# A change to a kernel

A Trainium2 kernel in raw Bass. Each change is traced through the code before it is run; then its result is given, and at the end why.

## The inputs

From the reference program:

~~~python
kernel_name = 'mk_seq_preln_d1_jaxref_r8_60f580'
_drawn_inputs = setup_inputs
def setup_inputs(seed: int=0):
    np.random.seed(seed)
    _w = jnp.asarray
    def _L0_attn_setup():
        import jax, jax.numpy as jnp
        import numpy as np
        DIM = 128
        H = 16
        HD = DIM // H
        BS = 64
        SPARSITY = 0.95
        SCALE = HD ** (-0.5)
        key = jax.random.key(seed)
        k1, k2, k3 = jax.random.split(key, 3)
        B, N = (2, 256)
        x = jax.random.normal(k1, (B, N, DIM), jnp.float32)
        qkv_w = jax.random.normal(k2, (3 * DIM, DIM), jnp.float32) * DIM ** (-0.5)
        proj_w = jax.random.normal(k3, (DIM, DIM), jnp.float32) * DIM ** (-0.5)
        proj_b = jnp.zeros((DIM,), jnp.float32)
        return {'x': x, 'qkv_w': qkv_w, 'proj_w': proj_w, 'proj_b': proj_b}
    _L0_attn_in = _L0_attn_setup()
    def _L0_ffn_setup():
        import jax, jax.numpy as jnp
        import numpy as np
        B, S, D, H, E, K = (4, 256, 128, 512, 4, 2)
        key = jax.random.key(seed)
        ks = jax.random.split(key, 7)
        s1 = 1.0 / np.sqrt(D)
        s2 = 1.0 / np.sqrt(H)
        return {'x': jax.random.normal(ks[0], (B, S, D), jnp.float32), 'w1': jax.random.uniform(ks[1], (E, D, H), jnp.float32, -s1, s1), 'b1': jax.random.uniform(ks[2], (E, H), jnp.float32, -s1, s1), 'w2': jax.random.uniform(ks[3], (E, H, D), jnp.float32, -s2, s2), 'b2': jax.random.uniform(ks[4], (E, D), jnp.float32, -s2, s2), 'wr': jax.random.uniform(ks[5], (D, E), jnp.float32, -s1, s1), 'br': jax.random.uniform(ks[6], (E,), jnp.float32, -s1, s1)}
    _L0_ffn_in = _L0_ffn_setup()
    _d = {'L0_attn_x': _L0_attn_in['x'], 'L0_attn_qkv_w': _L0_attn_in['qkv_w'], 'L0_attn_proj_w': _L0_attn_in['proj_w'], 'L0_attn_proj_b': _L0_attn_in['proj_b'], 'L0_ffn_w1': _L0_ffn_in['w1'], 'L0_ffn_b1': _L0_ffn_in['b1'], 'L0_ffn_w2': _L0_ffn_in['w2'], 'L0_ffn_b2': _L0_ffn_in['b2'], 'L0_ffn_wr': _L0_ffn_in['wr'], 'L0_ffn_br': _L0_ffn_in['br']}
    _x0 = _d['L0_attn_x']
    _d['L0_attn_x'] = jax.random.normal(jax.random.fold_in(jax.random.key(seed), 1), (16, 512, 128), dtype=_x0.dtype)
    del _x0
    return _d
def setup_inputs(seed=0):
    import zlib
    import numpy as np
    out = dict(_drawn_inputs(seed))
    spreads = {'L0_attn_proj_b': (0.0, 0.1)}
    factors = {}
    for name, (base, spread) in spreads.items():
        noise = np.random.default_rng([zlib.crc32(name.encode()), seed]).standard_normal(out[name].shape)
        drawn = base * np.exp(spread * noise) if base else spread * noise
        out[name] = jnp.asarray(drawn.astype(out[name].dtype))
    for name, factor in factors.items():
        out[name] = (out[name] * factor).astype(out[name].dtype)
    return out
~~~

## The kernel

This version passes the check below. Parts that the changes do not touch are left out, as marked.

~~~python
from contextlib import ExitStack
import numpy as np
import concourse.bass as bass
from concourse import mybir
F32 = mybir.dt.float32
F32R = mybir.dt.float32r
BF16 = mybir.dt.bfloat16
U32 = mybir.dt.uint32
U16 = mybir.dt.uint16
ALU = mybir.AluOpType
ACT = mybir.ActivationFunctionType
AXX = mybir.AxisListType.X
# ... lines 13 to 16 left out
BS = 64
M = N // BS
# ... lines 19 to 27 left out
KEYS = 2 * BS
PLANES = 3
KP = HQ * HD * PLANES
LOW, HIGH, VALUE = range(3)
# ... lines 32 to 39 left out
        self.full, self.free, self.at = full, free, {}
    def next(self, *use):
        self.at[use] = len(self.at) + 1
# ... lines 43 to 49 left out
def layer(nc, x, wqkv_t, wproj_t, proj_b, w1, b1_t, w2, b2, wr, br, ident, head_sum,
          head_one, block_rank, row_mine, row_base, expert_before, expert_rows, own_block, head_mask,
          query_rows, key_rows, out):
    with ExitStack() as ctx:
# ... lines 54 to 57 left out
        def sem(name):
            return ctx.enter_context(nc.semaphore(name))
# ... lines 60 to 90 left out
        qhi, qlo = qpair[:, 0, :], qpair[:, 1, :]
        qdiag = [sb(f"qdiag{i}", [KP, QUADS, HQ, N // 2], F32R) for i in range(2)]
        stage = sb("stage", [P, M, 3, BS], F32R)
        keys = [sb(f"keys{i}", [KP, M, QUADS, KEYS], F32R) for i in range(2)]
        vals = [sb(f"vals{i}", [P, M, KEYS]) for i in range(2)]
        qsum = sb("qsum", [P, M])
        ksum = sb("ksum", [P, M])
# ... lines 98 to 105 left out
        index = [sb(f"index{i}", [P, 1], U32) for i in range(2)]
# ... lines 107 to 118 left out
        mv2 = sb("mv2", [P, T, 2])
        veps2 = sb("veps2", [P, T])
        rstd2 = sb("rstd2", [P, T])
# ... lines 122 to 126 left out
        level, before = sb("level", [P, T, E, E]), sb("before", [P, T, E, E])
        earlier = sb("earlier", [P, T, E, E])
# ... lines 129 to 151 left out
        qtab = [nc.dram_tensor(f"q_table{i}", [P * PLANES, N], F32, kind="Internal").ap() for i in range(2)]
        constant = nc.dram_tensor("constant", [E, D], F32, kind="Internal").ap()
        s_ps = [ps(f"s_ps{i}", [P, 2 * N]) for i in range(2)]
        o_ps = ps("o_ps", [P, HQ, P])
# ... lines 156 to 166 stand in the diff
        bank_a, bank_v, bank_y = (Bank(sem(f"{n}_full"), sem(f"{n}_free")) for n in "avy")
        banks = {"a": (bank_a, a_ps), "v": (bank_v, v_ps), "y": (bank_y, y_ps)}
        dve_set, bias_hidden, bias_mask, experts_added, w1_copied, w1_split = (
            sem(n) for n in ("dve_set", "bias_hidden", "bias_mask", "experts_added", "w1_copied", "w1_split"))
        constant_out = sem("constant_out")
        mean_done, rstd_done, xpb_done, xn_done, xnhi_done = (
            sem(n) for n in ("mean_done", "rstd_done", "xpb_done", "xn_done", "xnhi_done"))
        veps_done, qk_done, index_done = (sem(n) for n in ("veps_done", "qk_done", "index_done"))
        q_zeroed = [sem(f"q_zeroed{g}") for g in range(2)]
        q_placed = [sem(f"q_placed{g}") for g in range(2)]
        scored, blockmaxed, shifted, exped, weighted_done = (
            sem(n) for n in ("scored", "blockmaxed", "shifted", "exped", "weighted_done"))
        o_copied, o_turned, att_done, k_high = sem("o_copied"), sem("o_turned"), sem("att_done"), sem("k_high")
        mean2_done, rstd2_done, xn2_done, split_hi, split_lo = (
            sem(n) for n in ("mean2_done", "rstd2_done", "xn2_done", "split_hi", "split_lo"))
        logits_less, gexp_done, up_full, gelued = (
            sem(n) for n in ("logits_less", "gexp_done", "up_full", "gelued"))
        gate_done, gates_out, summed = sem("gate_done"), sem("gates_out"), sem("summed")
        gate_in = [sem(f"gate_in{i}") for i in range(NG)]
        dve_step, tie_most, tie_turned = sem("dve_step"), sem("tie_most"), sem("tie_turned")
# ... lines 187 to 193 left out
        def times(b, ring):
            return b // ring + 1
        first = [(idn, ident), (wqkv, wqkv_t), (projb, proj_b)]
        second = [(hsum, head_sum), (rank, block_rank), (mine_of, row_mine), (rbase, row_base), (wproj, wproj_t),
                  (hone[0:HH].bitcast(U16), head_one), (hone[P // 2:P // 2 + HH].bitcast(U16), head_one)]
        heavy = [(w1_landing, w1.rearrange("e d h -> d e h")), (w2s, w2.rearrange("e (c p) d -> p (e c) d", p=P))]
        third = [(b1s, b1_t), (b2s, b2),
                 (earlier, expert_before), (erows, expert_rows),
# ... lines 202 to 208 stand in the diff
            return dram[:, :].rearrange("(n q) (d t s) -> t (q d) n s", q=HQ, d=HD, s=BS)[plane]
        def channels_of(dram):
            return dram[:, :].rearrange("(n h) (d c) -> (h d) n c", n=M, d=HD)
        def values_of(dram):
            return dram[:, :].rearrange("(n h) (d t s) -> t (h d) n s", n=M, d=HD, s=BS)[VALUE]
        def heads_of(ap):
            return ap.rearrange("p (h o) -> p h o", o=1)
        def block_ap(ap):
            return ap.rearrange("p (m s) -> p m s", s=BS)
        def bank_of(*use):
            return next(of for of, _ in banks.values() if use in of.at)
        def home_of(*use):
            return next(place for place in banks.values() if use in place[0].at)
        def pair_at(u):
            return divmod(u // 2, T)
        def tensor(pe):
# ... lines 225 to 238 left out
            def project(b, part, bank="a"):
                of, dst = banks[bank]
                was, part_of = of.next(part, b), slice("qkv".index(part) * D, ("qkv".index(part) + 1) * D)
                if bank != "a":
                    pe.wait_ge(bank_a.free, bank_a.at["xnT", b])
                if was:
                    pe.wait_ge(of.free, was)
                exact(dst[:], wqkvhi[:, part_of], wqkvlo[:, part_of], xnhi[:], xnlo[:]).then_inc(of.full, 1)
# ... lines 247 to 252 left out
            def scores(b, m):
# ... lines 254 to 256 left out
                if m == 0:
                    pe.wait_ge(own_k_in[j], STACKED * times(b, 2))
                if m % HALF == 0:
                    pe.wait_ge(sel_k_in[j][m // HALF], STACKED * times(b, 2))
# ... lines 261 to 264 left out
                for g in range(QUADS):
                    queries = qdiag[m // HALF][:, g, :, m % HALF * BS:(m % HALF + 1) * BS]
                    ins = pe.matmul(s_ps[i][:, g * HQ * BS:(g + 1) * HQ * BS].rearrange("p (h s) -> p h s", s=BS), keys[j][:, m, g, :],
# ... lines 268 to 270 left out
            def values(b, m):
                of, dst = banks["y" if b < 2 else "v"]
                was = of.next("values", b, m)
# ... lines 274 to 280 stand in the diff
                was = bank_v.next("max", b, m)
                pe.wait_ge(blockmaxed, 2 * (b * M + m) + 2)
                pe.wait_ge(bank_v.free, was)
                for k in range(2):
                    ins = pe.transpose(v_ps[:, k * P // 2:(k + 1) * P // 2].bitcast(BF16), rmax[m % 2][:, k, :], idn16[:])
                ins.then_inc(bank_v.full, 1)
            def shift(b, m):
                i = m % 2
                pe.wait_ge(bank_v.free, bank_v.at["max", b, m])
                for h in range(HH):
                    for half in range(2):
                        r = slice(half * P // 2, (half + 1) * P // 2)
                        ins = pe.matmul(s_ps[i][:, half * N + h * BS:half * N + (h + 1) * BS], hone[r, h, :], nmax[i][r, :],
                                        start=False, stop=True, skip_group_check=True)
                ins.then_inc(shifted, 1)
            def weighted(b, m):
# ... lines 297 to 299 left out
                pe.wait_ge(of.free, of.at["values", b, m])
# ... lines 301 to 372 left out
            def c_gates(b):
# ... lines 374 to 376 left out
                pe.transpose(a_ps[0:E * T, 0:P], gate[:].rearrange("p e t -> p (e t)"), idn[:]).then_inc(bank_a.full, 1)
            def c_turn(b, bank="y"):
# ... lines 379 to 381 left out
                pe.wait_ge(summed, (E - 1) * (b + 1))
                for k in range(T):
                    ins = pe.transpose(dst[:, k * P:(k + 1) * P], yT[:, k * P:(k + 1) * P], idn[:])
# ... lines 385 to 391 stand in the diff
                    ins = pe.matmul(y_ps[0:E, 0:D], g1m[:, k // C, k % C, :], w2s[:, k, :], start=(k == 0), stop=(k == UPS - 1))
                ins.then_inc(bank_y.full, 1)
            def bias_sum():
                was = bank_y.next("bias_sum", 0)
                pe.wait_ge(bank_y.free, was)
                pe.wait_ge(dve_set, ONES4)
                pe.matmul(y_ps[0:E, 0:D], ones4[:], cexp, start=True, stop=True).then_inc(bank_y.full, 1)
            def bias_columns():
                pe.wait_ge(bank_y.free, bank_y.next("bias_columns", 0))
                pe.wait_ge(experts_added, 1)
                pe.transpose(y_ps[:, 0:E], mexp, idn[0:E, 0:E]).then_inc(bank_y.full, 1)
            def keep_busy(times):
                pe.wait_ge(sel_out[0], 16)
                pe.wait_ge(bank_y.free, len(bank_y.at))
                for _ in range(times):
                    pe.matmul(y_ps[:, 0:3 * D], wqkvhi[:, 0:D], wqkvhi[:], start=True, stop=True)
            def begin(b):
                scores(b, 0)
                if b >= 1:
                    values(b, 0)
            def early(b):
                for m in range(M):
# ... lines 414 to 417 left out
                    if m + 1 < M and u >= 1:
                        values(b, m + 1)
                    shift(b, m)
                    if u == 0:
                        values(b, m)
                        values(b, m + 1)
                    if u >= 4 and u % 2 == 0:
                        o_columns(*pair_at(u - 4), "y")
                    if u >= 5 and u % 2:
                        o_project(*pair_at(u - 5), "y")
                    if u >= 3 and u % 2:
# ... lines 429 to 437 stand in the diff
                    if b == 1 and m == 6:
                        c_route(0, range(T))
                weighted(b, M - 1)
            pe.wait_ge(weights_in, FIRST)
            a_columns(0)
            pe.wait_ge(dve_set, WQKV_LO)
            project(0, "k", "y")
            project(0, "v", "v")
            project(0, "q")
            pe.wait_ge(attention_in, SECOND)
            a_products(0)
            a_columns(1)
            project(1, "k", "y")
            project(1, "v", "v")
            project(1, "q")
            a_products(1)
            a_columns(2)
# ... lines 455 to 460 stand in the diff
            for k in range(UPS):
                c_up(0, k)
                if k == 0:
# ... lines 464 to 559 left out
            pe.transpose(a_ps[0:1, 0:P], tiemax[:], idn[:]).then_inc(tie_turned, 1)
        def vector(v):
            steps = 0
            def step(ins):
                nonlocal steps
                steps += 1
                ins.then_inc(dve_step, 1)
                return steps
            def mean(src, stat, into, done):
                for k in range(T):
                    ins = v.bn_stats(stat[:, k, :], src[:, k, :])
                v.wait_ge(dve_step, step(ins))
# ... lines 572 to 574 left out
            def rows(src, m_v, rs, dst, done):
                for k in range(T):
                    ins = v.tensor_scalar(dst[:, k, :], src[:, k, :], m_v[:, k, 0:1], rs[:, k:k + 1], ALU.subtract, ALU.mult)
                ins.then_inc(done, 1)
            def a_stats(b):
                v.wait_ge(x_in[b % NX], 16 * times(b, NX))
# ... lines 581 to 586 left out
            def a_columns(b):
                v.wait_ge(xnhi_done, b + 1)
                v.tensor_tensor(xnlo[:], a_ps[:], xnhi[:].bitcast(F32), ALU.subtract).then_inc(bank_a.free, 1)
            def a_q_sum(b):
                v.wait_ge(bank_a.full, bank_a.at["q", b])
                return step(v.tensor_reduce(qsum[:], block_ap(a_ps[:]), AXX, ALU.add))
            def a_q_parts(b):
                if b >= 1:
# ... lines 595 to 600 stand in the diff
                total = step(v.tensor_reduce(ksum[:], kview, AXX, ALU.add))
                v.tensor_tensor(stage[:, :, 0, :], kview, stage[:, :, 1, :].bitcast(F32), ALU.subtract).then_inc(bank_a.free, 1)
                return total
            def a_k(b, bank="a"):
                of, src = banks[bank]
                kview = block_ap(src[:])
# ... lines 607 to 609 left out
                v.tensor_copy(stage[:, :, 1, :], kview).then_inc(k_high, 1)
                total = step(v.tensor_reduce(ksum[:], kview, AXX, ALU.add))
                v.wait_ge(k_high, b + 1)
                v.tensor_tensor(stage[:, :, 0, :], kview, stage[:, :, 1, :].bitcast(F32), ALU.subtract).then_inc(of.free, 1)
                return total
            def a_qk(total):
                v.wait_ge(dve_step, total)
                v.tensor_tensor(qk[:], heads_of(qsum[:]).broadcast_to([P, M, M]),
                                ksum[:].rearrange("p (o n) -> p o n", o=1).broadcast_to([P, M, M]),
                                ALU.mult).then_inc(qk_done, 1)
            def a_select(b):
# ... lines 621 to 625 left out
                v.wait_ge(dve_step, step(v.tensor_reduce(cown[:], crow[:].rearrange("p m n -> p n m"), AXX, ALU.add)))
                v.wait_ge(dve_step, step(v.tensor_reduce(ctop[:], cown[:], AXX, ALU.max)))
                v.wait_ge(dve_step, step(v.tensor_tensor(cties[:], cown[:], ctop[:].broadcast_to([P, M]), ALU.is_ge)))
                tied = step(v.tensor_reduce(ties[:, b:b + 1], cties[:], AXX, ALU.add))
                v.wait_ge(dve_step, step(v.tensor_tensor(crank[:], cties[:], rank[:], ALU.mult)))
                v.wait_ge(dve_step, step(v.tensor_reduce(cbest[:], crank[:], AXX, ALU.max)))
                if b >= 2:
                    v.wait_ge(gathered, 16 * (b - 1))
                v.tensor_scalar(index[j][:], cbest[:], -float(H), rbase[:], ALU.mult, ALU.add).then_inc(index_done, 1)
                return tied
            def block_max(b, m):
                u = b * M + m
                for half in range(2):
                    v.wait_ge(scored, 2 * u + 1 + half)
                    if half == 0 and u >= 2:
                        v.wait_ge(bank_v.full, bank_v.at["max", (u - 2) // M, (u - 2) % M])
# ... lines 642 to 644 left out
            def row_max(b, m):
                u = b * M + m
                v.wait_ge(bank_v.full, bank_v.at["max", b, m])
                if u >= 2:
                    v.wait_ge(shifted, u - 1)
                v.tensor_reduce(nmax[m % 2][:].rearrange("h (b c) -> h b c", b=2),
                                v_ps[:, 0:P].bitcast(BF16).rearrange("h (b g c) -> h b c g", b=2, g=4), AXX, ALU.max,
                                negate=True).then_inc(bank_v.free, 1)
            def o_rows(b, pair):
                n, src = b * T + pair, o_ps[:].rearrange("p a c -> p (a c)")
                if n < EARLY:
                    of, src = home_of("rows", b, pair)
# ... lines 657 to 660 left out
                v.wait_ge(dve_step, step(v.reciprocal(heads_of(rden[:]), heads[:, :, HD:HD + 1])))
                if n >= 1:
                    was = ("att", (n - 1) // T, (n - 1) % T)
                    v.wait_ge(bank_of(*was).full, bank_of(*was).at[was])
                v.tensor_tensor(att[:], heads[:, :, 0:HD], heads_of(rden[:]).broadcast_to([P, H, HD]),
                                ALU.mult).then_inc(of.free if n < EARLY else att_done, 1)
            def o_project(b, pair):
                of, src = home_of("proj", b, pair)
                v.wait_ge(of.full, of.at["proj", b, pair])
                if pair == 0:
                    v.wait_ge(xpb_done, b + 1)
                    if b >= N2:
                        v.wait_ge(out_done[b % N2], 16 * times(b - N2, N2))
# ... lines 674 to 679 left out
            def c_rows(b):
                v.wait_ge(rstd2_done, b + 1)
# ... lines 682 to 693 left out
            def c_logits(b):
# ... lines 695 to 701 left out
                v.tensor_tensor(gexp[:], logit[:], lmax[:].rearrange("p (t o) -> p t o", o=1).broadcast_to([P, T, E]),
                                ALU.subtract).then_inc(logits_less, 1)
# ... lines 704 to 706 left out
                v.wait_ge(dve_step, step(v.tensor_tensor(before[:], before[:], level[:], ALU.max)))
                return step(v.tensor_reduce(beats[:], before[:], AXX, ALU.add))
            def c_gates(b, ranked):
                v.wait_ge(dve_step, ranked)
                v.wait_ge(gexp_done, b + 1)
                v.wait_ge(dve_step, step(v.scalar_tensor_tensor(gexp[:], beats[:], 2.0, gexp[:], ALU.is_lt, ALU.mult)))
                v.wait_ge(dve_step, step(v.tensor_reduce(gsum[:], gexp[:], AXX, ALU.add)))
                v.wait_ge(dve_step, step(v.reciprocal(gsum[:], gsum[:])))
# ... lines 715 to 718 left out
            def c_gates_turned(b):
# ... lines 720 to 722 left out
                v.tensor_copy(gateT[:], a_ps[0:E * T, 0:P]).then_inc(bank_a.free, 1)
            def c_gated(b, e):
                of, i = bank_of("down", b, e), (E * b + e) % NG
                src = next(s for bank, s in banks.values() if bank is of)
                v.wait_ge(of.full, of.at["down", b, e])
                v.wait_ge(gate_in[i], 16 * times(E * b + e, NG))
                if b == 0 and e == 0:
                    v.wait_ge(bank_y.free, bank_y.at["bias_columns", 0])
                if b >= 1 and e == 0:
                    last = bank_of("turned", b - 1)
                    v.wait_ge(last.full, last.at["turned", b - 1])
                dst = yT if e == 0 else gate_cols[i]
                v.scalar_tensor_tensor(dst[:], src[:], mT[:, e:e + 1], gate_cols[i][:], ALU.add, ALU.mult).then_inc(of.free, 1)
            def c_add(b):
                of, i = bank_of("turned", b), b % N2
                src = next(s for bank, s in banks.values() if bank is of)
                v.wait_ge(of.full, of.at["turned", b])
                rows = x2[i][:].rearrange("p t d -> p (t d)")
                v.tensor_tensor(rows, src[:], rows, ALU.add).then_inc(of.free, 1)
            def bias_masked():
                v.wait_ge(bias_hidden, 1)
                v.wait_ge(experts_in, THIRD)
                v.tensor_tensor(g1m[:], erows[:], g1[:].rearrange("p e (c o) -> p e c o", o=1).broadcast_to([P, E, C, E]),
                                ALU.mult).then_inc(bias_mask, 1)
            def bias_out():
                v.wait_ge(bank_y.full, bank_y.at["bias_out", 0])
                v.tensor_tensor(cexp, y_ps[0:E, 0:D], b2s, ALU.add).then_inc(bank_y.free, 1)
            def bias_sum():
                v.wait_ge(bank_y.full, bank_y.at["bias_sum", 0])
                v.tensor_tensor(mexp, y_ps[0:E, 0:D], cexp, ALU.subtract).then_inc(bank_y.free, 1)
                v.wait_ge(bank_y.free, bank_y.at["bias_sum", 0])
# ... lines 754 to 765 left out
            v.wait_ge(weights_in, FIRST)
            v.tensor_copy(wqkvhi[:], wqkv[:]).then_inc(dve_set, 1)
            v.wait_ge(dve_set, WQKV_HI)
            v.tensor_tensor(wqkvlo[:], wqkv[:], wqkvhi[:].bitcast(F32), ALU.subtract).then_inc(dve_set, 1)
# ... lines 770 to 775 left out
            a_q_parts(0)
            v.wait_ge(attention_in, SECOND)
# ... lines 778 to 783 left out
            total = max(total, a_q_sum(1))
            a_qk(total)
            a_q_parts(1)
# ... lines 787 to 789 left out
            bias_masked()
            block_max(0, 0)
            for b in range(2):
# ... lines 793 to 811 stand in the diff
                    if b == 1 and m == 4:
                        c_rows(0)
                    if b == 1 and m == 6:
# ... lines 815 to 830 left out
            for b in range(2, B):
                ahead = b + 1 < B
                for m in range(M):
# ... lines 834 to 846 left out
                    if ahead and m == 2:
                        q_total = a_q_sum(b + 1)
                        a_q_parts(b + 1)
                    if ahead and m == 3:
                        k_total = a_k_low(b + 1)
# ... lines 852 to 888 left out
            v.tensor_reduce(tiemax[:], ties[:], AXX, ALU.max).then_inc(tie_most, 1)
            v.wait_ge(tie_turned, 1)
            v.wait_ge(dve_step, step(v.tensor_reduce(tieall[:], a_ps[0:1, 0:P], AXX, ALU.max)))
            v.tensor_scalar(tieflag[:], tieall[:], 1.5, None, ALU.is_gt)
        def scalar(act):
            def a_columns(b):
# ... lines 895 to 897 left out
                act.copy(xnhi[:], a_ps[:]).then_inc(xnhi_done, 1)
            def a_v(b, bank="a"):
                of, src = banks[bank]
# ... lines 901 to 908 stand in the diff
                act.copy(stage[:, :, 1, :], block_ap(a_ps[:])).then_inc(k_high, 1)
            def values(b, m):
                u = b * M + m
                of, src = home_of("values", b, m)
                act.wait_ge(of.full, of.at["values", b, m])
                if u >= 3:
                    act.wait_ge(weighted_done, u - 2)
                act.copy(vaug[u % 3][:, :, 0:HD], src[:, 0:P].rearrange("p (h d) -> p h d", d=HD)).then_inc(of.free, 1)
# ... lines 917 to 923 left out
            def o_copy(b, pair):
                n = b * T + pair
                act.wait_ge(weighted_done, 2 * n + 2)
                if 1 <= n <= EARLY:
                    was = ("rows", (n - 1) // T, (n - 1) % T)
                    act.wait_ge(bank_of(*was).full, bank_of(*was).at[was])
                elif n >= 1:
                    act.wait_ge(o_turned, n - EARLY)
                act.copy(oT[:].rearrange("p a c -> p (a c)"), o_ps[:].rearrange("p a c -> p (a c)")).then_inc(o_copied, 1)
            def o_columns(b, pair):
                n = b * T + pair
                of, src = home_of("att", b, pair)
                act.wait_ge(of.full, of.at["att", b, pair])
                if n >= 1:
                    was = ("proj", (n - 1) // T, (n - 1) % T)
                    act.wait_ge(bank_of(*was).full, bank_of(*was).at[was])
                act.copy(attT[:], src[:, 0:P]).then_inc(of.free, 1)
            def c_columns(b):
# ... lines 942 to 946 left out
                act.copy(xn2T[:], a_ps[:]).then_inc(bank_a.free, 1)
# ... lines 948 to 965 left out
            act.wait_ge(experts_in, THIRD)
# ... lines 967 to 969 left out
            for b in range(2):
                for m in range(M):
                    u = b * M + m
                    if m + 1 < M and u >= 1:
                        values(b, m + 1)
                    shift_exp(b, m)
                    if u == 0:
                        values(b, m)
                        values(b, m + 1)
                    if m in (2, 4, 6):
# ... lines 980 to 988 stand in the diff
                o_copy(b, T - 1)
                if b == 0:
                    values(1, 0)
            o_columns(1, T - 2)
            c_logits(0)
            for k in range(UPS):
# ... lines 995 to 997 left out
                if k == 8:
                    act.wait_ge(bank_y.full, bank_y.at["bias_columns", 0])
                    act.copy(mT[:], y_ps[:, 0:E]).then_inc(bank_y.free, 1)
                if k == UP_SPREAD:
                    values(2, 0)
# ... lines 1003 to 1032 left out
        def pool(g):
            inverses = 0
            def inverse(b, m_v, ve, rs, mean_of, done):
                nonlocal inverses
                inverses += 1
                g.wait_ge(mean_of, b + 1)
                g.tensor_scalar(ve[:], m_v[:, :, 1], EPS, None, ALU.add).then_inc(veps_done, 1)
                g.wait_ge(veps_done, inverses)
                g.tensor_tensor(rs[:], ve[:], neg_half[:], ALU.pow).then_inc(done, 1)
# ... lines 1042 to 1046 left out
            def a_select(b):
# ... lines 1048 to 1053 left out
                g.indirect_dma_start(
                    out=selected[:], out_offset=None, in_=table[b][:, :],
                    in_offset=bass.IndirectOffsetOnAxis(ap=index[j][:, 0:1], axis=0)).then_inc(gathered, 16)
            def c_split(b):
                g.wait_ge(split_hi, b + 1)
# ... lines 1059 to 1065 stand in the diff
            def c_sum(b, e):
                of = bank_of("down", b, e)
                g.wait_ge(of.free, of.at["down", b, e])
                if e >= 2:
# ... lines 1070 to 1076 left out
            inverse(0, mv, veps, rstd, mean_done, rstd_done)
            inverse(1, mv, veps, rstd, mean_done, rstd_done)
            zero_q(1)
            g.wait_ge(weights_in, FIRST)
            a_rows(0)
            a_select(0)
            a_rows(1)
            inverse(2, mv, veps, rstd, mean_done, rstd_done)
# ... lines 1085 to 1092 stand in the diff
            split_w1(3)
            inverse(3, mv, veps, rstd, mean_done, rstd_done)
            inverse(1, mv2, veps2, rstd2, mean2_done, rstd2_done)
            for b in range(2, B):
                for m in range(M):
                    if b + 1 < B:
                        if m == 1:
                            a_rows(b + 1)
                        if m == stages[3] + 1:
# ... lines 1102 to 1107 left out
                if b + 2 < B:
                    inverse(b + 2, mv, veps, rstd, mean_done, rstd_done)
                inverse(b, mv2, veps2, rstd2, mean2_done, rstd2_done)
# ... lines 1111 to 1116 left out
        def sync(s):
            def load_x(b):
                i = b % NX
                if b >= NX:
                    of = bank_of("proj", b - NX, T - 1)
                    s.wait_ge(of.free, of.at["proj", b - NX, T - 1])
                s.dma_start(xs[i][:], x[b].rearrange("(t p) d -> p t d", p=P)).then_inc(x_in[i], 16)
# ... lines 1124 to 1137 stand in the diff
                    s.wait_ge(scored, 2 * M * (b - 1))
                for t in range(PLANES):
                    s.dma_start(keys[b % 2][t::PLANES, :, :, 0:BS].bitcast(F32).rearrange("p m g k -> p (m g) k"),
                                key_rows_of(table[b], STACK[t])).then_inc(own_k_in[b % 2], 16)
            def put_q(b):
# ... lines 1143 to 1147 left out
                s.dma_start(into[:, 0, :], qhi.bitcast(F32)).then_inc(q_out, 16)
                s.dma_start(into[:, 1:3, :], qpair[:].bitcast(F32)).then_inc(q_out, 16)
            def place_q(b, half):
                s.wait_ge(q_out, 2 * 16 * (b + 1))
# ... lines 1152 to 1172 left out
            def take_values(b):
                for half in range(2):
                    s.wait_ge(sel_out[half], 16 * (b + 1))
                if b >= 2:
                    of = bank_of("values", b - 2, M - 1)
                    s.wait_ge(of.full, of.at["values", b - 2, M - 1])
                s.dma_start(vals[b % 2][:, :, BS:], values_of(chosen[b])).then_inc(sel_v_in[b % 2], 16)
# ... lines 1180 to 1190 left out
            def take_gate(b, e):
                n = E * b + e
                s.wait_ge(gates_out, 16 * (b + 1))
                if n >= NG:
                    b_was, e_was = divmod(n - NG, E)
                    if e_was == 0:
                        of = bank_of("down", b_was, e_was)
# ... lines 1198 to 1202 left out
            load_x(0)
            load(first, weights_in)
            load_x(1)
# ... lines 1206 to 1212 stand in the diff
            load(third, experts_in)
# ... lines 1214 to 1220 stand in the diff
            take_own(1)
            put_selected(1)
# ... lines 1223 to 1234 stand in the diff
            s.wait_ge(experts_added, 1)
            s.dma_start(constant, mexp).then_inc(constant_out, 16)
            for b in range(1, B):
                if b >= 2 and b + 2 < B:
                    load_x(b + 2)
                if b >= 3:
                    store(b - 3)
# ... lines 1242 to 1248 stand in the diff
                    place_q(b + 1, 1)
                if b >= 1:
                    put_gates(b - 1)
# ... lines 1252 to 1260 left out
            for b in range(B - N2, B):
                s.wait_ge(out_done[b % N2], 16 * times(b, N2))
# ... lines 1263 to 1269 left out
        turn, g_x, g_out = sem("turn"), sem("g_x"), sem("g_out")
# ... lines 1271 to 1297 left out
        def general_tensor(pe):
# ... lines 1299 to 1306 left out
            for n, name in enumerate("qk"):
                part = slice(n * D, (n + 1) * D)
                pe.wait_ge(turn, begins[name,])
                exact(a_ps[:], wqkvhi[:, part], wqkvlo[:, part], xnhi[:], xnlo[:]).then_inc(turn, 1)
# ... lines 1311 to 1316 left out
            pe.matmul(a_ps[:, 0:M * M], hsum[:], qk[:].rearrange("p m n -> p (m n)"), start=True, stop=True).then_inc(turn, 1)
            pe.wait_ge(turn, begins["bias columns",])
            pe.transpose(a_ps[0:M * M, 0:P], ceq[:].rearrange("p m n -> p (m n)"), idn[:]).then_inc(turn, 1)
            for h in range(H):
                for k in range(T):
# ... lines 1322 to 1329 left out
                    pe.wait_ge(turn, begins["values", h, k])
# ... lines 1331 to 1334 left out
            for k in range(T):
                pe.wait_ge(turn, begins["att", k])
                pe.transpose(v_ps[:, 0:P], gatt[:, k, :], idn[:]).then_inc(turn, 1)
                pe.wait_ge(turn, begins["project", k])
# ... lines 1339 to 1359 left out
        def general_vector(v):
# ... lines 1361 to 1378 left out
            v.tensor_tensor(xnlo[:], a_ps[:], xnhi[:].bitcast(F32), ALU.subtract).then_inc(turn, 1)
            for name, total in (("q sum", qsum), ("k sum", ksum)):
                v.wait_ge(turn, begins[name,])
                v.tensor_reduce(total[:], block_ap(a_ps[:]), AXX, ALU.add).then_inc(turn, 1)
            v.wait_ge(turn, begins["qk",])
            v.tensor_tensor(qk[:], heads_of(qsum[:]).broadcast_to([P, M, M]),
                            ksum[:].rearrange("p (o n) -> p o n", o=1).broadcast_to([P, M, M]), ALU.mult).then_inc(turn, 1)
# ... lines 1386 to 1389 left out
            v.tensor_reduce(cmax[:], crow[:], AXX, ALU.max).then_inc(turn, 1)
# ... lines 1391 to 1397 left out
            v.tensor_copy(gbias, a_ps[0:M * M, 0:P]).then_inc(turn, 1)
            for h in range(H):
# ... lines 1400 to 1403 left out
                for k in range(T):
                    v.wait_ge(turn, begins["max", h, k])
                    v.tensor_reduce(gmax[:], s_ps[0][:, 0:N], AXX, ALU.max, negate=True).then_inc(turn, 1)
                    v.wait_ge(turn, begins["scale", h, k])
                    v.tensor_scalar(gmax[:], gmax[:], SCALE, None, ALU.mult).then_inc(turn, 1)
                    v.wait_ge(turn, begins["inverse", h, k])
# ... lines 1410 to 1423 left out
            v.tensor_reduce(lmax[:], logit[:], AXX, ALU.max).then_inc(turn, 1)
# ... lines 1425 to 1431 left out
            v.tensor_tensor(gexp[:], logit[:], lmax[:].rearrange("p (t o) -> p t o", o=1).broadcast_to([P, T, E]),
                            ALU.subtract).then_inc(turn, 1)
# ... lines 1434 to 1438 left out
            v.tensor_reduce(beats[:], before[:], AXX, ALU.add).then_inc(turn, 1)
# ... lines 1440 to 1442 left out
            v.tensor_reduce(gsum[:], gexp[:], AXX, ALU.add).then_inc(turn, 1)
# ... lines 1444 to 1448 left out
            for e in range(E):
                v.wait_ge(turn, begins["constant", e])
                for k in range(T):
                    ins = v.scalar_tensor_tensor(x2[0][:, k, :], gm[:, e * D:(e + 1) * D], gate[:, e, k:k + 1], x2[0][:, k, :],
                                                 ALU.mult, ALU.add)
                ins.then_inc(turn, 1)
            for e in range(E):
                v.wait_ge(turn, begins["add", e])
                for k in range(T):
                    ins = v.scalar_tensor_tensor(x2[0][:, k, :], y_ps[:, k * P:(k + 1) * P], gate[:, e, k:k + 1], x2[0][:, k, :],
# ... lines 1459 to 1485 left out
        def general_pool(g):
            def inverse(names, m_v, ve, rs):
                g.wait_ge(turn, begins[names[0],])
                g.tensor_scalar(ve[:], m_v[:, :, 1], EPS, None, ALU.add).then_inc(turn, 1)
                g.wait_ge(turn, begins[names[1],])
                g.tensor_tensor(rs[:], ve[:], neg_half[:], ALU.pow).then_inc(turn, 1)
# ... lines 1492 to 1561 left out
~~~

## The check

Each version is built for the chip and then run in the instruction-level simulator with its race detector on. The run must end, and the outputs must be finite and agree with the reference within bounds. A version can fail by a data race, a semaphore race, a deadlock, NaN or inf, wrong values, a read of memory that it has not written, or a refusal by the build. The simulator fills memory that was never written with NaN and refuses most reads of bytes that still belong to an earlier tile.

## Change 1, to the kernel above

~~~diff
--- before.py
+++ after.py
@@ -156,11 +156,13 @@
         v_ps = ps("v_ps", [P, N])
         a_ps = ps("a_ps", [P, N])
         y_ps = ps("y_ps", [P, N])
-        weights_in, attention_in, experts_in, heavy_in = (
-            sem(n) for n in ("weights_in", "attention_in", "experts_in", "heavy_in"))
+        weights_in, attention_in, experts_in, heavy_in, w2_in = (
+            sem(n) for n in ("weights_in", "attention_in", "experts_in", "heavy_in", "w2_in"))
         x_in = [sem(f"x_in{i}") for i in range(NX)]
         table_out, q_out = sem("table_out"), sem("q_out")
-        own_k_in, own_v_in, sel_v_in = ([sem(f"{n}{i}") for i in range(2)] for n in ("own_k_in", "own_v_in", "sel_v_in"))
+        q_high = sem("q_high")
+        own_k_in, sel_v_in = ([sem(f"{n}{i}") for i in range(2)] for n in ("own_k_in", "sel_v_in"))
+        v_staged = sem("v_staged")
         sel_k_in = [[sem(f"sel_k_in{i}{half}") for half in range(2)] for i in range(2)]
         gathered, sel_out = sem("gathered"), [sem(f"sel_out{half}") for half in range(2)]
         out_done = [sem(f"out_done{i}") for i in range(N2)]
@@ -202,7 +204,7 @@
                  (wrs, wr), (brs, br), (own, own_block),
                  (hmask, head_mask)]
         PLACED = HQ * 16
-        FIRST, SECOND, THIRD, HEAVY = 16 * len(first), 16 * len(second), 16 * len(third), 16 * len(heavy)
+        FIRST, SECOND, THIRD = 16 * len(first), 16 * len(second), 16 * len(third)
         STACKED = 16 * PLANES
         stages = (2, 3, 4, 5)
         def key_rows_of(dram, plane):
@@ -274,7 +276,8 @@
                 if was:
                     pe.wait_ge(of.free, was)
                 if m == 0:
-                    pe.wait_ge(own_v_in[b % 2], 16 * times(b, 2))
+                    own_of = bank_of("v", b)
+                    pe.wait_ge(own_of.free, own_of.at["v", b])
                     pe.wait_ge(sel_v_in[b % 2], 16 * times(b, 2))
                 pe.transpose(dst[:, 0:P], vals[b % 2][:, m, :], idn[:]).then_inc(of.full, 1)
             def row_max(b, m):
@@ -385,7 +388,7 @@
                 ins.then_inc(of.full, 1)
             def bias_out():
                 was = bank_y.next("bias_out", 0)
-                pe.wait_ge(heavy_in, HEAVY)
+                pe.wait_ge(w2_in, 16)
                 pe.wait_ge(bank_y.free, was)
                 pe.wait_ge(bias_mask, 1)
                 for k in range(UPS):
@@ -429,9 +432,9 @@
                         o_rows(*pair_at(u - 3), "v")
                     if m >= 1:
                         weighted(b, m - 1)
-                    if b == 0 and m in stages[:3]:
-                        project(2, "qkv"[stages.index(m)])
-                    if b == 0 and m == stages[3]:
+                    if b == 0 and m in (2, 4):
+                        project(2, "k" if m == 2 else "v")
+                    if b == 0 and m == 6:
                         a_products(2)
                     if b == 1 and m == 5:
                         c_columns(0)
@@ -455,6 +458,7 @@
             keep_busy(10)
             begin(0)
             pe.wait_ge(dve_set, IDN16)
+            project(2, "q")
             early(0)
             begin(1)
             early(1)
@@ -595,6 +599,15 @@
                     v.wait_ge(q_out, 2 * 16 * b)
                 v.wait_ge(dve_step, step(v.tensor_copy(qhi, a_ps[:])))
                 v.tensor_tensor(qlo, a_ps[:], qhi.bitcast(F32), ALU.subtract).then_inc(bank_a.free, 1)
+            def a_q_low(b):
+                v.wait_ge(q_high, 1)
+                v.tensor_tensor(qlo, a_ps[:], qhi.bitcast(F32), ALU.subtract).then_inc(bank_a.free, 1)
+            def a_k_sum(b):
+                v.wait_ge(bank_a.full, bank_a.at["k", b])
+                return step(v.tensor_reduce(ksum[:], block_ap(a_ps[:]), AXX, ALU.add))
+            def a_k_rest(b):
+                v.wait_ge(k_high, b + 1)
+                v.tensor_tensor(stage[:, :, 0, :], block_ap(a_ps[:]), stage[:, :, 1, :].bitcast(F32), ALU.subtract).then_inc(bank_a.free, 1)
             def a_k_low(b):
                 kview = block_ap(a_ps[:])
                 v.wait_ge(k_high, b + 1)
@@ -793,19 +806,22 @@
                 for m in range(M):
                     u = b * M + m
                     row_max(b, m)
+                    if u == 0:
+                        q_total = a_q_sum(2)
+                    if u == 2:
+                        a_q_low(2)
+                    if u == 3:
+                        k_total = a_k_sum(2)
+                    if u == 4:
+                        a_k_rest(2)
+                        a_qk(max(q_total, k_total))
                     if m + 1 < M:
                         block_max(b, m + 1)
                     if u >= 5 and u % 2:
                         o_project(*pair_at(u - 5))
                     if u >= 3 and u % 2:
                         o_rows(*pair_at(u - 3))
-                    if b == 0 and m == 2:
-                        q_total = a_q_sum(2)
-                        a_q_parts(2)
-                    if b == 0 and m == 3:
-                        k_total = a_k_low(2)
-                        a_qk(max(q_total, k_total))
-                    if b == 0 and m == 5:
+                    if b == 0 and m == 6:
                         tied = a_select(2)
                     if b == 1 and m == 3:
                         c_stats(0)
@@ -901,8 +917,15 @@
                 act.wait_ge(of.full, of.at["v", b])
                 if b >= 1:
                     act.wait_ge(table_out, 16 * b)
-                    act.wait_ge(own_v_in[(b - 1) % 2], 16 * times(b - 1, 2))
-                act.copy(stage[:, :, 2, :].bitcast(F32), block_ap(src[:])).then_inc(of.free, 1)
+                act.copy(stage[:, :, VALUE, :].bitcast(F32), block_ap(src[:])).then_inc(v_staged, 1)
+                if b >= 2:
+                    last = bank_of("values", b - 2, M - 1)
+                    act.wait_ge(last.full, last.at["values", b - 2, M - 1])
+                act.copy(vals[b % 2][:, :, 0:BS], block_ap(src[:])).then_inc(of.free, 1)
+            def a_q_high(b):
+                act.wait_ge(bank_a.full, bank_a.at["q", b])
+                act.wait_ge(q_out, 2 * 16 * b)
+                act.copy(qhi, a_ps[:]).then_inc(q_high, 1)
             def a_k_high(b):
                 act.wait_ge(bank_a.full, bank_a.at["k", b])
                 act.wait_ge(table_out, 16 * b)
@@ -980,9 +1003,11 @@
                         o_copy(b, (m - 2) // 2)
                     if u >= 4 and u % 2 == 0:
                         o_columns(*pair_at(u - 4))
-                    if b == 0 and m == stages[1]:
+                    if b == 0 and m == 1:
+                        a_q_high(2)
+                    if b == 0 and m == 2:
                         a_k_high(2)
-                    if b == 0 and m == stages[2]:
+                    if b == 0 and m == 4:
                         a_v(2)
                     if b == 1 and m == 5:
                         c_columns(0)
@@ -1059,7 +1084,7 @@
                 g.tensor_tensor(xn2lo[:], xn2T[:], xn2hi[:].bitcast(F32), ALU.subtract).then_inc(split_lo, 1)
             def split_w1(e):
                 if e == 0:
-                    g.wait_ge(heavy_in, HEAVY)
+                    g.wait_ge(heavy_in, 16)
                 g.tensor_copy(w1hi[:, e, :], w1_landing[:, e, :]).then_inc(w1_copied, 1)
                 g.wait_ge(w1_copied, e + 1)
                 g.tensor_tensor(w1lo[:, e, :], w1_landing[:, e, :], w1hi[:, e, :].bitcast(F32), ALU.subtract).then_inc(w1_split, 1)
@@ -1085,8 +1110,8 @@
             a_select(1)
             a_rows(2)
             a_select(2)
+            inverse(0, mv2, veps2, rstd2, mean2_done, rstd2_done)
             split_w1(0)
-            inverse(0, mv2, veps2, rstd2, mean2_done, rstd2_done)
             split_w1(1)
             split_w1(2)
             c_split(0)
@@ -1124,14 +1149,10 @@
             def load(arrays, arrived):
                 for dst, src in arrays:
                     s.dma_start(dst if isinstance(dst, bass.AP) else dst[:], src).then_inc(arrived, 16)
-            def put_table(b, of_k, of_v):
+            def put_table(b, of_k):
                 s.wait_ge(of_k.free, of_k.at["k", b])
-                s.wait_ge(of_v.free, of_v.at["v", b])
+                s.wait_ge(v_staged, b + 1)
                 s.dma_start(channels_of(table[b]), stage[:].bitcast(F32).rearrange("p n t s -> p n (t s)")).then_inc(table_out, 16)
-                if b >= 2:
-                    of = bank_of("values", b - 2, M - 1)
-                    s.wait_ge(of.full, of.at["values", b - 2, M - 1])
-                s.dma_start(vals[b % 2][:, :, 0:BS], stage[:, :, VALUE, :].bitcast(F32)).then_inc(own_v_in[b % 2], 16)
             def take_own(b):
                 s.wait_ge(table_out, 16 * (b + 1))
                 if b >= 2:
@@ -1206,7 +1227,7 @@
             s.wait_ge(dve_set, HONE_ZERO)
             load(second, attention_in)
             load_x(2)
-            put_table(0, bank_y, bank_v)
+            put_table(0, bank_y)
             put_q(0)
             take_own(0)
             place_q(0, 0)
@@ -1214,7 +1235,7 @@
             put_selected(0)
             take_keys(0, 0)
             take_values(0)
-            put_table(1, bank_y, bank_v)
+            put_table(1, bank_y)
             take_keys(0, 1)
             place_q(0, 1)
             put_q(1)
@@ -1223,12 +1244,13 @@
             take_selected(1)
             put_q(2)
             place_q(1, 0)
-            put_table(2, bank_a, bank_a)
+            put_table(2, bank_a)
             place_q(1, 1)
-            load(heavy, heavy_in)
+            load(heavy[:1], heavy_in)
             take_own(2)
             put_selected(2)
             take_selected(2)
+            load(heavy[1:], w2_in)
             place_q(2, 0)
             load_x(3)
             place_q(2, 1)
@@ -1242,7 +1264,7 @@
                 if b >= 2 and b + 1 < B:
                     put_q(b + 1)
                     place_q(b + 1, 0)
-                    put_table(b + 1, bank_a, bank_a)
+                    put_table(b + 1, bank_a)
                     take_own(b + 1)
                     put_selected(b + 1)
                     take_selected(b + 1)
~~~

### Trace

1. The diff, hunk by hunk.
 - Semaphores: adds `w2_in`, `q_high`, `v_staged` and drops `own_v_in`.
 - The constant `HEAVY` goes.
 - PE `values`: at m == 0 the wait on `own_v_in` becomes a wait on the free count of the "v" bank.
 - PE `bias_out`: waits `w2_in` 16.
 - PE `early(0)`: k is projected at m 2, v at m 4, `a_products(2)` runs at m 6, and `project(2, "q")` moves ahead of `early(0)`.
 - DVE: new `a_q_low`, `a_k_sum`, `a_k_rest`, spread over u 0 to 4; `a_select(2)` moves to m 6.
 - ACT: `a_v` now also writes `vals[b % 2][:, :, 0:BS]`; new `a_q_high`; calls sit at m 1, 2, 4.
 - Pool: `split_w1` waits 16, and `inverse(0, mv2, ...)` goes before `split_w1(0)`.
 - Sync: `put_table` loses its vals DMA and that DMA's wait; the heavy load is split in two.

2. Heavy split. `heavy` has two entries, w1_landing then w2s. `load(heavy[:1], heavy_in)` gives 16 for w1 and `load(heavy[1:], w2_in)` gives 16 for w2s. `split_w1(0)` reads only w1_landing and waits 16; `bias_out` reads w2s and waits `w2_in` 16. Each semaphore carries one DMA, so 16 means all of it landed, which is what the Trainium skill's DMA page requires. Other readers of w2s are in left-out lines.

3. `v_staged`. `a_v` increments it once per b on the first copy, and `put_table(b)` waits b + 1: values 1, 2, 3 for b 0, 1, 2. The stage write for b still waits `table_out` 16·b, so the previous table DMA has read stage. This closes.

4. Operands of the new ACT copies. `a_ps` to `qhi` (float32r in SBUF) and a bank to `vals` (fp32 in SBUF) are PSUM reads by ScalarE, which may read PSUM. `vals` own half is [P, M, BS], the same shape as `block_ap(src[:])`. These are legal.

5. q for b = 2. `a_q_high(2)` waits `q_out` 2·16·2 = 64: puts 0 and 1 make two DMAs of 16 each, hence 64, so qpair is no longer being read. `a_q_low(2)` waits `q_high` 1, the only increment. Can ACT read `a_ps` while DVE sums it? `a_q_sum(2)` is in DVE u 0, ahead of `row_max(0, 1)`. PE `shift(0, 1)` consumes that row max, and ACT reaches m 1's `a_q_high` only after `shift_exp(0, 1)`. DVE's queue is strict FIFO, so the sum comes before the copy, and that closes.

6. k for b = 2. `a_k_sum(2)` at u 3 waits `bank_a.full` only, while ACT's `a_k_high(2)` at m 2 waits the same full. `k_high` is waited on only later, in `a_k_rest`. Does anything separate the two reads of a_ps? DVE reaches u 3 after `row_max(0, 3)`, whose printed wait on `shifted` is u − 1 = 2, and that does not imply ACT has finished m 2. The printed lines give no order, and the Trainium skill's PSUM page lists ACT-read against DVE-read of one bank × quadrant as a collision. It is possible; whether the streams overlap depends on timing and on left-out waits.

7. Own values for b = 0 and 1. `a_v` writes `vals[0]` and `vals[1]` with no WAR wait, as no earlier reader exists. The increment of `of.free` now sits on the second copy, and PE `values(b, 0)` waits `own_of.free` at `at["v", b]`. Each use of a bank frees once and the next use waits for it, so that count implies the vals copy finished. The key ("v", 2) exists by then, since `project(2, "v")` is issued in `early(0)`, before any `values(2, 0)`. This closes.

8. Own values for b = 2, the first trip with a reused buffer. `a_v(2)` contains:
 `last = bank_of("values", b - 2, M - 1)` and `act.wait_ge(last.full, last.at["values", b - 2, M - 1])`.
 With N = 512 and BS = 64, M is 8, so this is the transpose `values(0, 7)`. As a WAR guard it is right: `vals[0]` is read by PE until then. But it formerly stood on sync's queue, inside `put_table(2, ...)`; now it stands on ACT's, and ACT is strict FIFO.

9. Where ACT issues it: `if b == 0 and m == 4: a_v(2)`. At that point ACT has done these copies:
 - m 0: `values(0, 0)` and `values(0, 1)` (the u == 0 case).
 - m 1 to m 4: `values(0, 2)`, `values(0, 3)`, `values(0, 4)`, `values(0, 5)`.
 `values(0, 6)` is ACT's copy in iteration m 5, which stands after `a_v(2)` in the queue.

10. Can PE complete `values(0, 7)` without ACT's m 5? In `early(0)` it is issued by `values(b, m + 1)` at m 6. The bank is `banks["y" if b < 2 else "v"]`, so y. The code is `was = of.next("values", b, m)` then `if was: pe.wait_ge(of.free, was)`. `next` stores `len(self.at) + 1`; its return line is left out, but the later waits use it as the number of earlier uses. One of those uses is `values(0, 6)`, issued at PE's m 5, and only ACT's copy `...then_inc(of.free, 1)` at m 5 frees it.

11. Can another increment make up the count? Bank y's uses each free once, and each waits for its predecessor, so a missing free from `values(0, 6)` cannot be replaced. PE's `o_project(0, 0)` on "y" at m 5 comes after `values(0, 6)` too and gives no spare increment. The cycle: ACT in `a_v(2)` waits `values(0, 7)` full; PE waits for bank y's free from `values(0, 6)`; that copy is behind `a_v(2)` on ACT.

12. Could `a_v(2)` be blocked or skipped earlier? Its own predecessors: `project(2, "v")` at PE m 4 needs `bank_a.free` from `a_k_rest(2)` at DVE u 4, which needs `k_high` 3, given by ACT m 2. So v is projected, the stage copy runs and ACT arrives at the wait. The cycle depends on no timing.

13. Remaining places. `inverse(0, mv2, ...)` before `split_w1(0)` keeps the same waits. `a_select(2)` at m 6 follows `a_products(2)` on PE, past the point where ACT already stands.

14. Weighing: the k read pair in step 6 is only possible, depending on overlap. The cycle in steps 8 to 11 holds on every schedule, in the first batch. The forecast is a deadlock with ACT standing in `a_v(2)`.

Verdict before the run: it deadlocks (chance of passing: 3 in 100).

### Result

The version failed with a data race.

~~~text
PsumBankConflict: PSUM bank conflict (core 0): DVE READ(a_ps) and the earlier Activation READ(a_ps) both use PSUM bank 6, partitions 0-31, and nothing orders them: the earlier instruction is Activation instruction #19 and engine DVE is only synchronized with Activation instructions through #15.
Prior Instruction I-12427 : ACT TensorCopy wait:S[table_out]>=32 out=[dt.float32r@stage_set+64:[[1536, 128], [192, 8], [1, 64]]] in=[dt.float32@a_ps_set:[[512, 128], [1, 512]]]  update:S[k_high]++1
Current Instruction I-9324 : DVE TensorReduce wait:S[a_full]>=9 out=[dt.float32@ksum_set:[[8, 128], [1, 8]]] in=[dt.float32@a_ps_set:[[512, 128], [64, 8], [1, 64]]] op=AluOpType.add axis=AxisListType.X  update:S[dve_step]++1
~~~

## Trying a fix

Step 6: `a_k_sum(2)` waits only `a_full` 9, so DVE's I-9324 knows ACT through #15, not #19, `a_k_high(2)`'s copy I-12427, in bank 6. It needs `k_high` 3. Steps 8 to 11's cycle also needs `a_v(2)` behind ACT's `values(0, 7)`, hence m 6.

~~~diff
--- before.py
+++ after.py
@@ -605,4 +605,5 @@
             def a_k_sum(b):
                 v.wait_ge(bank_a.full, bank_a.at["k", b])
+                v.wait_ge(k_high, b + 1)
                 return step(v.tensor_reduce(ksum[:], block_ap(a_ps[:]), AXX, ALU.add))
             def a_k_rest(b):
@@ -1008,5 +1009,5 @@
                     if b == 0 and m == 2:
                         a_k_high(2)
-                    if b == 0 and m == 4:
+                    if b == 0 and m == 6:
                         a_v(2)
                     if b == 1 and m == 5:
~~~

`k_high` reaches 3 only when ACT's copy has completed, so the two reads are ordered. At m 6 ACT has already copied `values(0, 7)`, so the wait in `a_v(2)` is met. `a_products(2)` now likely waits for ACT's m 6, whose printed needs all precede it on PE. The risk is a left-out wait that closes another cycle, or a race later in the run; both seem less likely than a pass. Chance of passing: 77 in 100.

The patched version passed the check.

The run confirms that the patched version passes; it was not run on a chip. The `k_high` wait cures the race by ordering DVE's sum behind ACT's copy. The wait left in `a_k_rest` is now redundant. Moving `a_v(2)` to m 6 breaks the cycle by the printed lines, but no run met that deadlock or tested the hunk alone. The try said that the cycle needs `a_v(2)` behind ACT's `values(0, 7)`, which asks for too much: the wait is for the transpose, and the copy that steps 8 to 11 find missing is `values(0, 6)`, at ACT's m 5. It gives up the earlier own-values copy. The forecast's wait of `a_products(2)` rests on left-out lines.

## Why change 1 failed

The deciding rule is on the Trainium skill's PSUM page: two engines on one bank and quadrant collide, reads against reads included. One full count that releases both readers orders neither. Before the change, `a_k_low` waited `k_high` at b + 1 before the sum, so DVE read after ACT had finished.

A run on the chip would go wrong if the two reads overlapped: the page measured ScalarE-read with VectorE-read raising `PSUM_COLLISION`, with wrong data read.

The trace in hindsight. Step 6 reached the exact pair and then called it "possible; whether the streams overlap depends on timing and on left-out waits". Step 14 ranked it below the deadlock for that reason. The check needs no overlap: it reports two accesses when, in the message's words, "nothing orders them", and it rests that on synchronization counts.

Step 12 already held the order: `a_v(2)` needs the free count from `a_k_rest(2)`, which stands after `a_k_sum(2)` on DVE and needs `k_high` from ACT's m 2 copy. Both members of the pair are therefore issued before ACT can reach the wait of steps 8 to 11, so the race is met first.

The cycle of steps 8 to 11 holds by the printed lines and by step 10's reading of `next`, whose return line is left out, but no run reached it. The patched version does not have it: ACT calls `a_v(2)` at m 6, after its copy of `values(0, 7)`.

To carry over. When two engines access the same quadrant of one PSUM bank, even if both only read, check that the wait ordering them stands before the first access on the later engine; a shared full count does not order them. Rank an unordered pair by where it is issued relative to a deadlock, not by whether the accesses overlap in time.
